# A change to a kernel

A Trainium2 kernel in Tile for eight cores. Each change is traced through the code before it is run; then its result is given, and at the end why.

## The inputs

From the reference program:

~~~python
kernel_name = 'mk_seq_preln_d1_jaxref_r8_923712'
_drawn_inputs = setup_float32
def setup_float32(seed: int=0):
    np.random.seed(seed)
    _w = jnp.asarray
    def _L0_attn_setup():
        import jax, jax.numpy as jnp
        import numpy as np
        D_MODEL = 128
        D_STATE = 16
        D_CONV = 4
        EXPAND = 2
        D_INNER = EXPAND * D_MODEL
        DT_RANK = (D_MODEL + 15) // 16
        BATCH = 2
        SEQLEN = 256
        key = jax.random.key(0)
        ks = jax.random.split(key, 8)
        s = lambda k, shape, scale: jax.random.normal(k, shape, dtype=jnp.float32) * scale
        return {'x': s(ks[0], (BATCH, SEQLEN, D_MODEL), 1.0), 'W_in': s(ks[1], (D_MODEL, 2 * D_INNER), D_MODEL ** (-0.5)), 'conv_w': s(ks[2], (D_INNER, 1, D_CONV), 0.3), 'conv_b': jnp.zeros((D_INNER,), dtype=jnp.float32), 'W_x': s(ks[3], (D_INNER, DT_RANK + 2 * D_STATE), D_INNER ** (-0.5)), 'W_dt': s(ks[4], (DT_RANK, D_INNER), 2.0 * DT_RANK ** (-0.5)), 'b_dt': s(ks[5], (D_INNER,), 0.1), 'A_log': jnp.log(jnp.tile(jnp.arange(1, D_STATE + 1, dtype=jnp.float32), (D_INNER, 1))), 'D': jnp.ones((D_INNER,), dtype=jnp.float32), 'W_out': s(ks[6], (D_INNER, D_MODEL), D_INNER ** (-0.5))}
    _L0_attn_in = _L0_attn_setup()
    def _L0_ffn_setup():
        import jax, jax.numpy as jnp
        import numpy as np
        B, T, C = (4, 256, 128)
        E, FF, TOPK = (8, 256, 2)
        key = jax.random.key(0)
        k1, k2, k3, k4 = jax.random.split(key, 4)
        s_in = 1.0 / np.sqrt(C)
        s_ff = 1.0 / np.sqrt(FF)
        return {'x': jax.random.normal(k1, (B, T, C), dtype=jnp.float32), 'gate_w': jax.random.normal(k2, (E, C), dtype=jnp.float32) * s_in, 'w1': jax.random.normal(k3, (E, FF, C), dtype=jnp.float32) * s_in, 'w2': jax.random.normal(k4, (E, C, FF), dtype=jnp.float32) * s_ff}
    _L0_ffn_in = _L0_ffn_setup()
    _d = {'L0_attn_x': _L0_attn_in['x'], 'L0_attn_W_in': _L0_attn_in['W_in'], 'L0_attn_conv_w': _L0_attn_in['conv_w'], 'L0_attn_conv_b': _L0_attn_in['conv_b'], 'L0_attn_W_x': _L0_attn_in['W_x'], 'L0_attn_W_dt': _L0_attn_in['W_dt'], 'L0_attn_b_dt': _L0_attn_in['b_dt'], 'L0_attn_A_log': _L0_attn_in['A_log'], 'L0_attn_D': _L0_attn_in['D'], 'L0_attn_W_out': _L0_attn_in['W_out'], 'L0_ffn_gate_w': _L0_ffn_in['gate_w'], 'L0_ffn_w1': _L0_ffn_in['w1'], 'L0_ffn_w2': _L0_ffn_in['w2']}
    _x0 = _d['L0_attn_x']
    _d['L0_attn_x'] = jax.random.normal(jax.random.fold_in(jax.random.key(0), 1), (32, 256, 128), dtype=_x0.dtype)
    del _x0
    return _d
def setup_float32(seed=0):
    import zlib
    import numpy as np
    out = dict(_drawn_inputs(seed))
    spreads = {'L0_attn_conv_b': (0.0, 0.1), 'L0_attn_D': (1.0, 0.2)}
    factors = {'L0_attn_b_dt': 3.332}
    for name, (base, spread) in spreads.items():
        noise = np.random.default_rng([zlib.crc32(name.encode()), seed]).standard_normal(out[name].shape)
        drawn = base * np.exp(spread * noise) if base else spread * noise
        out[name] = jnp.asarray(drawn.astype(out[name].dtype))
    for name, factor in factors.items():
        out[name] = (out[name] * factor).astype(out[name].dtype)
    return out
def setup_inputs():
    return {k: jnp.asarray(v).astype(jnp.bfloat16) for k, v in setup_float32(0).items()}
~~~

## The kernel

This version passes the check below.

~~~python
import concourse.bass as bass
import concourse.tile as tile
from concourse import mybir
from contextlib import ExitStack
F32 = mybir.dt.float32
BF = mybir.dt.bfloat16
AF = mybir.ActivationFunctionType
ALU = mybir.AluOpType
ET = mybir.EngineType
PSUM = bass.MemoryType.PSUM
NE = 8
NS = 16
UNITS = [(0, 2), (2, 1), (3, 1)]
def tok(ap, j):
    base = (j // 2) * 256
    return ap[:, base + j % 2:base + 256:2]
def input_shard_spec():
    return {"L0_attn_x": (("core_a", "core_b", "hbm"), None, None)}
def kernel(tc, ins, outs):
    nc = tc.nc
    out = outs[0]
    x_d = ins["L0_attn_x"]
    groups = [list(range(8))]
    nu = len(UNITS)
    with ExitStack() as es:
        cp = es.enter_context(tc.sbuf_pool(name="const", bufs=1))
        hp = es.enter_context(tc.sbuf_pool(name="head", bufs=2))
        wp = es.enter_context(tc.sbuf_pool(name="work", bufs=2))
        dp = es.enter_context(tc.tile_pool(name="dscr", bufs=1, space=bass.MemoryType.DRAM))
        pb = es.enter_context(tc.tile_pool(name="pb", bufs=3, space=PSUM))
        py = es.enter_context(tc.tile_pool(name="py", bufs=2, space=PSUM))
        pm = es.enter_context(tc.tile_pool(name="pm", bufs=3, space=PSUM))
        x_sb = {}
        for u, (s0, ns) in enumerate(UNITS):
            x_sb[u] = cp.tile([128, 2 * ns, 128], BF, name=f"x{u}")
        def load_x(u, eng):
            s0, ns = UNITS[u]
            eng.dma_start(out=x_sb[u][:].rearrange("p (s j) c -> p s (j c)", j=2),
                          in_=x_d[s0:s0 + ns, :, :].rearrange("s (p j) c -> p s (j c)", j=2))
        load_x(0, nc.sync)
        cwr = cp.tile([128, 256, 4], BF, name="cwr")
        nc.scalar.dma_start(out=cwr[:], in_=ins["L0_attn_conv_w"][:, :, :].rearrange("d o k -> (o d k)").partition_broadcast(128).rearrange("p (d k) -> p d k", k=4))
        w_in = cp.tile([128, 512], BF, name="w_in")
        nc.sync.dma_start(out=w_in[:], in_=ins["L0_attn_W_in"][:, :])
        a_log = cp.tile([128, 2, NS], BF, name="a_log")
        nc.scalar.dma_start(out=a_log[:], in_=ins["L0_attn_A_log"][:, :].rearrange("(j p) n -> p j n", p=128))
        smb = cp.tile([6, 128], BF, name="smb")
        for i, k in enumerate(["L0_attn_conv_b", "L0_attn_b_dt", "L0_attn_D"]):
            nc.sync.dma_start(out=smb[2 * i:2 * i + 2, :], in_=ins[k][:].rearrange("(j p) -> j p", p=128))
        w_x = cp.tile([128, 2, 40], BF, name="w_x")
        nc.sync.dma_start(out=w_x[:], in_=ins["L0_attn_W_x"][:, :].rearrange("(j p) n -> p j n", p=128))
        w_dt = cp.tile([8, 256], BF, name="w_dt")
        nc.sync.dma_start(out=w_dt[:], in_=ins["L0_attn_W_dt"][:, :])
        load_x(1, nc.sync)
        load_x(2, nc.sync)
        w_out = cp.tile([128, 2, 128], BF, name="w_out")
        nc.sync.dma_start(out=w_out[:], in_=ins["L0_attn_W_out"][:, :].rearrange("(j p) c -> p j c", p=128))
        gw = cp.tile([8, 128], BF, name="gw")
        nc.sync.dma_start(out=gw[:], in_=ins["L0_ffn_gate_w"][:, :])
        w1 = cp.tile([128, NE, 2, 128], BF, name="w1")
        w2 = cp.tile([128, NE, 256], BF, name="w2")
        ones = cp.tile([128, 128], BF, name="ones")
        nc.vector.memset(ones[:], 1.0)
        ident = cp.tile([128, 128], BF, name="ident")
        nc.gpsimd.affine_select(out=ident[:], in_=ones[:], pattern=[[1, 128]], compare_op=ALU.is_equal,
                                fill=0.0, base=0, channel_multiplier=-1)
        mhalf = cp.tile([128, 4], F32, name="mhalf")
        nc.vector.memset(mhalf[:], -0.5)
        eps = cp.tile([128, 1], F32, name="eps")
        nc.vector.memset(eps[:], 1e-5)
        sm = cp.tile([128, 3, 2], F32, name="sm")
        negA = cp.tile([128, 2, NS], F32, name="negA")
        expA = cp.tile([128, 2, NS], F32, name="expA")
        wk = [cp.tile([128, 4, 128], BF, name=f"wk{i}") for i in range(2)]
        dD = cp.tile([128, 2, 128], BF, name="dD")
        gT = cp.tile([128, 8], BF, name="gT")
        w1T = cp.tile([128, NE, 256], BF, name="w1T")
        w2T = cp.tile([128, NE, 2, 128], BF, name="w2T")
        S = {}
        for u, (s0, ns) in enumerate(UNITS):
            S[u] = dict(ntt=2 * ns, T=256 * ns, ns=ns, s0=s0, G=2 // ns)
        def ln_stats(u, src, tag, on_act):
            ntt = S[u]["ntt"]
            st = wp.tile([128, ntt, 6], F32, name="st", tag="st" + tag)
            mv = wp.tile([128, ntt, 2], F32, name="mv", tag="mv" + tag)
            for j in range(ntt):
                nc.vector.bn_stats(out=st[:, j, :], in_=src[:, j, :])
            for j in range(ntt):
                nc.vector.bn_aggr(out=mv[:, j, :], in_=st[:, j, :])
            rs = wp.tile([128, ntt], F32, name="rstd", tag="rstd" + tag)
            if on_act:
                nc.scalar.activation(out=rs[:], in_=mv[:, :, 1], func=AF.Ln, bias=eps[:])
                nc.scalar.activation(out=rs[:], in_=rs[:], func=AF.Exp, scale=-0.5)
            else:
                nc.vector.tensor_scalar(out=rs[:], in0=mv[:, :, 1], scalar1=1e-5, scalar2=None, op0=ALU.add)
                nc.gpsimd.tensor_tensor(out=rs[:], in0=rs[:], in1=mhalf[:, 0:ntt], op=ALU.pow)
            return mv, rs
        def ln_apply(u, src, dst, mv, rs):
            for j in range(S[u]["ntt"]):
                nc.vector.tensor_scalar(out=dst[:, j, :], in0=src[:, j, :], scalar1=mv[:, j, 0:1],
                                        scalar2=rs[:, j:j + 1], op0=ALU.subtract, op1=ALU.mult)
        def head_a(u):
            d = S[u]
            ntt, ns = d["ntt"], d["ns"]
            mv, rs = ln_stats(u, x_sb[u], "a", u == 0)
            yield
            yield
            xln = hp.tile([128, ntt, 128], BF, name="xln", tag="xln", bufs=1)
            ln_apply(u, x_sb[u], xln, mv, rs)
            yield
            xT = hp.tile([128, ns, 260], BF, name="xT")
            nc.gpsimd.memset(xT[:, :, 0:4], 0.0)
            ps = pm.tile([128, ns, 256], BF, name="ps_t", tag="mm")
            for j in range(ntt):
                nc.tensor.transpose(ps[:, j // 2, (j % 2) * 128:(j % 2) * 128 + 128], xln[:, j, :], ident[:])
            yield
            nc.vector.tensor_copy(xT[:, :, 4:260].rearrange("p s (q j) -> p s j q", j=2), ps[:].rearrange("p s (j q) -> p s j q", j=2))
            d["xT"] = xT
        def head_u(u):
            d = S[u]
            ntt, T, ns, xT = d["ntt"], d["T"], d["ns"], d["xT"]
            uu = d["u"] = hp.tile([128, 2, T], BF, name=f"uu{u}", bufs=1)
            d["rs"] = hp.tile([128, 2, T], BF, name=f"rs{u}", bufs=1)
            for dt in range(2):
                ps = pm.tile([128, T], F32, name="ps_c", tag="mm")
                for k in range(4):
                    nc.tensor.matmul(ps[:].rearrange("p (s t) -> p s t", s=ns), lhsT=wk[dt][:, k, :],
                                     rhs=xT[:, :, 1 + k:257 + k], start=(k == 0), stop=(k == 3))
                nc.scalar.activation(out=uu[:, dt, :], in_=ps[:], func=AF.Silu, bias=sm[:, 0, dt:dt + 1])
                yield
        def head_r(u):
            d = S[u]
            T, ns = d["T"], d["ns"]
            for dt in range(2):
                ps = pm.tile([128, T], F32, name="ps_r", tag="mm")
                nc.tensor.matmul(ps[:].rearrange("p (s t) -> p s t", s=ns), lhsT=w_in[:, 256 + dt * 128:384 + dt * 128],
                                 rhs=d["xT"][:, :, 4:260], start=True, stop=True)
                nc.scalar.activation(out=d["rs"][:, dt, :], in_=ps[:], func=AF.Silu)
                yield
        def head_x(u):
            d = S[u]
            ntt, T, uu = d["ntt"], d["T"], d["u"]
            ps = pm.tile([40, T], F32, name="ps_x", tag="mm")
            for dt in range(2):
                nc.tensor.matmul(ps[:], lhsT=w_x[:, dt, :], rhs=uu[:, dt, :], start=(dt == 0), stop=(dt == 1))
            psb = pm.tile([128, ntt, NS], F32, name="ps_B", tag="mm")
            for j in range(ntt):
                for dt in range(2):
                    nc.tensor.matmul(psb[:, j, :], lhsT=tok(uu[:, dt, :], j), rhs=w_x[:, dt, 8:24],
                                     start=(dt == 0), stop=(dt == 1))
            yield
            dbc = d["dbc"] = hp.tile([40, T], BF, name="dbc")
            nc.vector.tensor_copy(dbc[:], ps[:])
            bt = d["bt"] = hp.tile([128, ntt, NS], BF, name="bt")
            nc.vector.tensor_copy(bt[:], psb[:])
            scr = dp.tile([NS, T], BF, name=f"scr{u}")
            nc.sync.dma_start(out=scr[:], in_=dbc[24:40, :])
            crep = d["crep"] = hp.tile([128, NS, T], BF, name=f"crep{u}", bufs=1)
            for q in range(4):
                nc.sync.dma_start(out=crep[:, 4 * q:4 * q + 4, :], in_=scr[4 * q:4 * q + 4, :].partition_broadcast(128))
            d["diag"] = hp.tile([128, ntt, NS, 128], BF, name=f"diag{u}", bufs=1)
            yield
        def head_d(u):
            d = S[u]
            T, dbc = d["T"], d["dbc"]
            dl = d["dl"] = hp.tile([128, 2, T], BF, name=f"dl{u}", bufs=1)
            for dt in range(2):
                ps = pm.tile([128, T], F32, name="ps_d", tag="mm")
                nc.tensor.matmul(ps[:], lhsT=w_dt[:, dt * 128:(dt + 1) * 128], rhs=dbc[0:8, :], start=True, stop=True)
                nc.scalar.activation(out=dl[:, dt, :], in_=ps[:], func=AF.Softplus, bias=sm[:, 1, dt:dt + 1])
                yield
        def head_e(u):
            d = S[u]
            ntt, T, ns, dl = d["ntt"], d["T"], d["ns"], d["dl"]
            du = hp.tile([128, 2, T], BF, name="du", tag="du", bufs=1)
            duT = d["duT"] = hp.tile([128, ntt, 256], BF, name=f"duT{u}", bufs=1)
            pst = pm.tile([128, ntt, 256], BF, name="ps_t2", tag="mm")
            for dt in range(2):
                nc.vector.tensor_tensor(out=du[:, dt, :], in0=dl[:, dt, :], in1=d["u"][:, dt, :], op=ALU.mult)
                for j in range(ntt):
                    nc.tensor.transpose(pst[:, j, dt * 128:(dt + 1) * 128], tok(du[:, dt, :], j), ident[:])
            for s in range(2):
                if s < ns:
                    nc.vector.memset(dl[:, :, s * 256:s * 256 + 1], 1e30)
            yield
            nc.vector.tensor_copy(duT[:], pst[:])
            d["yg"] = hp.tile([128, 2, T], BF, name="yg")
            yield
        load = dict(v=0.0, p=0.0)
        def diag(u, n0, n1):
            d = S[u]
            for j in range(d["ntt"]):
                nc.gpsimd.affine_select(out=d["diag"][:, j, n0:n1, :], in_=d["bt"][:, j, n0:n1, None].to_broadcast([128, n1 - n0, 128]),
                                        pattern=[[0, n1 - n0], [1, 128]], compare_op=ALU.is_equal, fill=0.0, base=0,
                                        channel_multiplier=-1)
                load["p"] += 0.1 + 0.12 * (n1 - n0)
                yield
        def diag_all(u, step):
            for n0 in range(0, NS, step):
                yield from diag(u, n0, n0 + step)
        STEPS = []
        for u in range(nu):
            for dt in range(2):
                for n in range(0, NS, S[u]["G"]):
                    STEPS.append((u, dt, n))
        NSTEP = len(STEPS)
        first = {u: min(i for i, s in enumerate(STEPS) if s[0] == u) for u in range(nu)}
        at_, bt_, ht_, hct, yt = {}, {}, {}, {}, {}
        eptr = [0]
        def exps_to(g):
            while eptr[0] < min(g, NSTEP) and "dl" in S[STEPS[eptr[0]][0]]:
                u, dt, n = STEPS[eptr[0]]
                d = S[u]
                T, G = d["T"], d["G"]
                a = wp.tile([128, G, T], F32, name="a", tag="a", bufs=16)
                for i in range(G):
                    nc.scalar.activation(out=a[:, i, :], in_=d["dl"][:, dt, :], func=AF.Exp, scale=negA[:, dt, n + i:n + i + 1])
                at_[eptr[0]] = a
                eptr[0] += 1
        def emit_b(g):
            if g >= NSTEP:
                return
            u, dt, n = STEPS[g]
            d = S[u]
            T, G = d["T"], d["G"]
            b = bt_[g] = pb.tile([128, 512], F32, name="b", tag="b")
            for i in range(G):
                for j in range(d["ntt"]):
                    nc.tensor.matmul(tok(b[:, i * T:(i + 1) * T], j), lhsT=d["duT"][:, j, dt * 128:(dt + 1) * 128],
                                     rhs=d["diag"][:, j, n + i, :], start=True, stop=True)
        def emit_scan(g):
            h = ht_[g] = wp.tile([128, 512], BF, name="h", tag="h", bufs=6)
            nc.vector.tensor_tensor_scan(out=h[:], data0=at_.pop(g)[:].rearrange("p g t -> p (g t)"), data1=bt_.pop(g)[:],
                                         initial=0.0, op0=ALU.mult, op1=ALU.add)
            load["v"] += 1.12
        def emit_hc(g):
            u, dt, n = STEPS[g]
            d = S[u]
            hc = hct[g] = wp.tile([128, 512], BF, name="hc", tag="hc", bufs=6)
            if load["p"] + 1.11 <= load["v"] + 1.5:
                eng = nc.gpsimd
                load["p"] += 1.11
            else:
                eng = nc.vector
                load["v"] += 0.34
            eng.tensor_tensor(out=hc[:], in0=ht_.pop(g)[:], in1=d["crep"][:, n:n + d["G"], :].rearrange("p g t -> p (g t)"), op=ALU.mult)
        def emit_y(g):
            u, dt, n = STEPS[g]
            d = S[u]
            T, G = d["T"], d["G"]
            if n == 0:
                yt[(u, dt)] = py.tile([128, T], F32, name="y", tag="y")
            y = yt[(u, dt)]
            hc = hct.pop(g)
            for i in range(G):
                nc.tensor.matmul(y[:], lhsT=ident[:], rhs=hc[:, i * T:(i + 1) * T], start=(n + i == 0), stop=False)
            if n + G == NS:
                nc.tensor.matmul(y[:], lhsT=dD[:, dt, :], rhs=d["u"][:, dt, :], start=False, stop=True)
        def emit_yg(g):
            u, dt, n = STEPS[g]
            d = S[u]
            if n + d["G"] == NS:
                nc.vector.tensor_tensor(out=d["yg"][:, dt, :], in0=yt.pop((u, dt))[:], in1=d["rs"][:, dt, :], op=ALU.mult)
                load["v"] += 0.6
        def tail_a(u):
            d = S[u]
            ntt, T = d["ntt"], d["T"]
            po = pm.tile([128, ntt, 128], F32, name="ps_o", tag="mm")
            for j in range(ntt):
                for dt in range(2):
                    nc.tensor.matmul(po[:, j, :], lhsT=tok(d["yg"][:, dt, :], j), rhs=w_out[:, dt, :],
                                     start=(dt == 0), stop=(dt == 1))
            yield
            x1 = d["x1"] = hp.tile([128, ntt, 128], F32, name="x1")
            nc.vector.tensor_tensor(out=x1[:], in0=po[:], in1=x_sb[u][:], op=ALU.add)
            mv, rs = ln_stats(u, x1, "b", False)
            load["v"] += 1.8
            yield
            yield
            xn = hp.tile([128, ntt, 128], BF, name="xn", tag="xln", bufs=1)
            ln_apply(u, x1, xn, mv, rs)
            load["v"] += 1.0
            yield
            ps = pm.tile([128, T], BF, name="ps_t3", tag="mm")
            for j in range(ntt):
                nc.tensor.transpose(ps[:, j * 128:(j + 1) * 128], xn[:, j, :], ident[:])
            yield
            xnT = d["xnT"] = hp.tile([128, T], BF, name="xnT")
            nc.vector.tensor_copy(xnT[:], ps[:])
            pr = pm.tile([128, ntt, NE], F32, name="ps_g", tag="mm")
            for j in range(ntt):
                nc.tensor.matmul(pr[:, j, :], lhsT=xnT[:, j * 128:(j + 1) * 128], rhs=gT[:], start=True, stop=True)
            yield
            sc = wp.tile([128, ntt, NE], F32, name="sc", tag="sc")
            nc.vector.tensor_copy(sc[:], pr[:])
            mx = wp.tile([128, ntt, 8], F32, name="mx", tag="mx")
            rp = wp.tile([128, ntt, 8], F32, name="rp", tag="rp")
            for j in range(ntt):
                nc.vector.max(out=mx[:, j, :], in_=sc[:, j, :])
            ms = wp.tile([128, ntt], F32, name="ms", tag="ms")
            nc.vector.tensor_tensor(out=ms[:], in0=mx[:, :, 0], in1=mx[:, :, 1], op=ALU.add)
            nc.vector.memset(mx[:, :, 2:8], 3e38)
            ex = wp.tile([128, ntt, NE], F32, name="ex", tag="ex")
            nc.vector.scalar_tensor_tensor(out=ex[:], in0=ms[:, :, None].to_broadcast([128, ntt, NE]), scalar=-0.5, in1=sc[:],
                                           op0=ALU.mult, op1=ALU.add)
            for j in range(ntt):
                nc.vector.match_replace(out=rp[:, j, :], in_to_replace=mx[:, j, :], in_values=sc[:, j, :], imm_value=-3e38)
            nc.vector.tensor_tensor(out=rp[:], in0=rp[:], in1=sc[:], op=ALU.not_equal)
            load["v"] += 2.0
            d.update(ex=ex, rp=rp)
            yield
        def gate(u):
            d = S[u]
            ex, rp = d["ex"], d["rp"]
            cw = d["cw"] = hp.tile([128, d["ntt"], NE], F32, name="cw")
            nc.scalar.activation(out=ex[:], in_=ex[:], func=AF.Tanh)
            yield
            nc.vector.tensor_scalar(out=ex[:], in0=ex[:], scalar1=0.5, scalar2=0.5, op0=ALU.mult, op1=ALU.add)
            nc.vector.tensor_tensor(out=cw[:], in0=ex[:], in1=rp[:], op=ALU.mult)
        def moe(u):
            d = S[u]
            ntt, T = d["ntt"], d["T"]
            acc = py.tile([128, ntt, 128], F32, name="acc", tag="y")
            gt = gate(u)
            next(gt)
            hs, pe, ye = {}, {}, {}
            for e in range(NE + 3):
                if e == 1:
                    for _ in gt:
                        pass
                if 2 <= e < NE + 2:
                    k = e - 2
                    ye[k] = wp.tile([128, ntt, 128], BF, name="ye", tag="ye", bufs=2)
                    nc.vector.tensor_tensor(out=ye[k][:], in0=pe.pop(k)[:], in1=d["cw"][:, :, k:k + 1].to_broadcast([128, ntt, 128]), op=ALU.mult)
                    load["v"] += 0.07 + 0.13 * ntt
                if 1 <= e < NE + 1:
                    k = e - 1
                    pe[k] = pm.tile([128, ntt, 128], F32, name="ps_e", tag="mm")
                    for j in range(ntt):
                        for f in range(2):
                            nc.tensor.matmul(pe[k][:, j, :], lhsT=hs[k][:, f, j * 128:(j + 1) * 128], rhs=w2T[:, k, f, :],
                                             start=(f == 0), stop=(f == 1))
                    hs.pop(k)
                if e < NE:
                    hs[e] = wp.tile([128, 2, T], BF, name="hs", tag="hs", bufs=3)
                    if T == 256:
                        ps = pm.tile([128, 2, T], F32, name="ps_h", tag="mm")
                        for f in range(2):
                            nc.tensor.matmul(ps[:, f, :], lhsT=w1T[:, e, f * 128:(f + 1) * 128], rhs=d["xnT"][:], start=True, stop=True)
                        nc.scalar.activation(out=hs[e][:], in_=ps[:], func=AF.Silu)
                    else:
                        for f in range(2):
                            ps = pm.tile([128, T], F32, name="ps_h", tag="mm")
                            nc.tensor.matmul(ps[:], lhsT=w1T[:, e, f * 128:(f + 1) * 128], rhs=d["xnT"][:], start=True, stop=True)
                            nc.scalar.activation(out=hs[e][:, f, :], in_=ps[:], func=AF.Silu)
                if e >= 3 or (e >= 2 and False):
                    k = e - 3
                    nc.tensor.matmul(acc[:], lhsT=ident[:], rhs=ye.pop(k)[:], start=(k == 0), stop=(k == NE - 1))
                yield
            ob = d["ob"] = hp.tile([128, ntt, 128], BF, name="ob")
            nc.vector.tensor_tensor(out=ob[:], in0=acc[:], in1=d["x1"][:], op=ALU.add)
            load["v"] += 0.6
        def send(u):
            d = S[u]
            ntt, ns, s0 = d["ntt"], d["ns"], d["s0"]
            ev = cp.tile([128, 8, ntt * 128], BF, name=f"ev{u}")
            ob = d["ob"]
            with tc.collective(replica_groups=groups, shared_outs=[ev[:]], sems=1) as cc:
                (rv,) = cc.sems
                cc.remote_dma_broadcast_einops(ev[:], ob[:].rearrange("p j c -> p (j c)"), remote_sem=rv, repeat="R p f -> S p R f")
                cc.wait_inc(rv, 16, acquire=[ev[:]])
            ov = out[:, :, :].rearrange("(r s) l c -> r s l c", r=8)
            for s in range(ns):
                nc.sync.dma_start(out=ov[:, s0 + s, :, :].rearrange("r (p j) c -> p r (j c)", j=2),
                                  in_=ev[:, :, s * 256:(s + 1) * 256])
        def setup_a():
            nc.scalar.preload_act_table_set("natural_log_exp_and_others")
            nc.scalar.activation(out=expA[:], in_=a_log[:], func=AF.Exp)
        def setup_b():
            nc.scalar.preload_act_table(AF.Silu)
            cv = cwr[:].rearrange("p d k -> p k d")
            nc.vector.tensor_tensor(out=wk[0][:], in0=cv[:, :, 0:128], in1=w_in[:, None, 0:128].to_broadcast([128, 4, 128]), op=ALU.mult)
            nc.gpsimd.tensor_tensor(out=wk[1][:], in0=cv[:, :, 128:256], in1=w_in[:, None, 128:256].to_broadcast([128, 4, 128]), op=ALU.mult)
        def setup_s():
            pg = pm.tile([128, 6], BF, name="ps_sm", tag="mm")
            nc.tensor.transpose(pg[:], smb[:], ident[0:6, 0:6])
            nc.vector.tensor_copy(sm[:].rearrange("p i j -> p (i j)"), pg[:])
        def setup_c():
            nc.sync.dma_start(out=w1[:], in_=ins["L0_ffn_w1"][:, :, :].rearrange("e (j p) c -> p e j c", p=128))
            nc.sync.dma_start(out=w2[:], in_=ins["L0_ffn_w2"][:, :, :].rearrange("e c f -> c e f"))
        def setup_w():
            pg = pm.tile([128, 8], BF, name="ps_gt", tag="mm")
            nc.tensor.transpose(pg[:], gw[:], ident[0:8, 0:8])
            nc.scalar.copy(gT[:], pg[:])
            yield
            for q in range(4):
                ps = pm.tile([128, 2, 256], BF, name="ps_w1", tag="mm")
                for i in range(2):
                    for f in range(2):
                        nc.tensor.transpose(ps[:, i, f * 128:(f + 1) * 128], w1[:, 2 * q + i, f, :], ident[:])
                nc.scalar.copy(w1T[:, 2 * q:2 * q + 2, :], ps[:])
                yield
            for q in range(4):
                ps = pm.tile([128, 2, 2, 128], BF, name="ps_w2", tag="mm")
                for i in range(2):
                    for f in range(2):
                        nc.tensor.transpose(ps[:, i, f, :], w2[:, 2 * q + i, f * 128:(f + 1) * 128], ident[:])
                nc.scalar.copy(w2T[:, 2 * q:2 * q + 2, :, :], ps[:])
                yield
        def chain(*gens):
            for gn in gens:
                yield from gn
        def run(gn):
            for _ in gn:
                pass
        def call(fn):
            fn()
            return
            yield
        def mk_burst_heads():
            for u in (1, 2):
                yield from head_a(u)
            yield "burst"
            yield from head_r(0)
            for u in (1, 2):
                yield from head_u(u)
                yield from head_r(u)
            for u in (1, 2):
                yield from head_x(u)
            for u in (1, 2):
                yield from head_d(u)
            yield "end"
            for u in (1, 2):
                yield from head_e(u)
        def mk_moe(u):
            yield from tail_a(u)
            yield "burst"
            yield from moe(u)
            yield "end"
            send(u)
        AHEAD = 13
        LY = 4
        with tc.manual_schedule(engines={ET.Activation, ET.PE, ET.DVE, ET.Pool}):
            setup_a()
            ha = head_a(0)
            next(ha)
            setup_b()
            for _ in ha:
                pass
            setup_s()
            run(head_u(0))
            run(head_x(0))
            setup_c()
            run(diag(0, 0, 2))
            run(head_d(0))
            nc.vector.tensor_scalar(out=negA[:], in0=expA[:], scalar1=-1.0, scalar2=None, op0=ALU.mult)
            for dt in range(2):
                nc.vector.tensor_scalar(out=dD[:, dt, :], in0=ident[:], scalar1=sm[:, 2, dt:dt + 1], scalar2=None, op0=ALU.mult)
            run(head_e(0))
            run(diag(0, 2, 4))
            load.update(v=0.0, p=2.0)
            tasks = []
            pool_bg = chain(*[diag(0, n0, n0 + 4) for n0 in (4, 8, 12)])
            burst = [False]
            emit_b(0)
            emit_b(1)
            pool_q = [pool_bg]
            bh = mk_burst_heads()
            sched = {0: [bh], 20: [setup_w()]}
            for u in range(1, nu):
                sched.setdefault(first[u] + LY + 2, []).append(mk_moe(u - 1))
            rate = {id(bh): 2}
            diag_started = set()
            g = 0
            while g < NSTEP + LY + 2:
                tasks += sched.get(g, [])
                if g < NSTEP and not burst[0]:
                    exps_to(g + AHEAD)
                for t in list(tasks):
                    for _ in range(rate.get(id(t), 1) if burst[0] else 1):
                        r = next(t, "done")
                        if r == "done":
                            tasks.remove(t)
                            break
                        elif r == "burst":
                            burst[0] = True
                            exps_to(g + 15)
                        elif r == "end":
                            burst[0] = False
                for u in (1, 2):
                    if "bt" in S[u] and u not in diag_started:
                        diag_started.add(u)
                        pool_q.append(diag_all(u, 4))
                emit_b(g + 2)
                if g < NSTEP:
                    exps_to(g + 1)
                    emit_scan(g)
                if 0 <= g - 1 < NSTEP:
                    emit_hc(g - 1)
                npc = 2 if g < 6 else 1
                for _ in range(npc):
                    while pool_q:
                        if next(pool_q[0], "done") == "done":
                            pool_q.pop(0)
                        else:
                            break
                if 0 <= g - LY < NSTEP:
                    emit_y(g - LY)
                if 0 <= g - LY - 1 < NSTEP:
                    emit_yg(g - LY - 1)
                g += 1
            for t in tasks:
                run(t)
            run(tail_a(nu - 1))
            run(moe(nu - 1))
            send(nu - 1)
~~~

## The check

Each version is built for the chip and then run in the instruction-level simulator with its race detector on. The run must end, and the outputs must be finite and agree with the reference within bounds. A version can fail by a data race, a semaphore race, a deadlock, NaN or inf, wrong values, a read of memory that it has not written, or a refusal by the build. The simulator fills memory that was never written with NaN and refuses most reads of bytes that still belong to an earlier tile. Tile gives a tile its slot at its first write; tiles of one tag take their slots in the order in which the code first writes them, while other ready work may be reordered; a deadlock over slots is found when the kernel is built.

## Change 1, to the kernel above

~~~diff
--- before.py
+++ after.py
@@ -10,7 +10,7 @@
 PSUM = bass.MemoryType.PSUM
 NE = 8
 NS = 16
-UNITS = [(0, 2), (2, 1), (3, 1)]
+UNITS = [(0, 1), (1, 2), (3, 1)]
 def tok(ap, j):
     base = (j // 2) * 256
     return ap[:, base + j % 2:base + 256:2]
@@ -76,6 +76,10 @@
         gT = cp.tile([128, 8], BF, name="gT")
         w1T = cp.tile([128, NE, 256], BF, name="w1T")
         w2T = cp.tile([128, NE, 2, 128], BF, name="w2T")
+        def warm(n):
+            ps = pm.tile([128, 128], F32, name="ps_w", tag="mm")
+            for i in range(n):
+                nc.tensor.matmul(ps[:], lhsT=ones[:], rhs=ones[:], start=True, stop=True)
         S = {}
         for u, (s0, ns) in enumerate(UNITS):
             S[u] = dict(ntt=2 * ns, T=256 * ns, ns=ns, s0=s0, G=2 // ns)
@@ -237,7 +241,7 @@
             u, dt, n = STEPS[g]
             d = S[u]
             hc = hct[g] = wp.tile([128, 512], BF, name="hc", tag="hc", bufs=6)
-            if load["p"] + 1.11 <= load["v"] + 1.5:
+            if g < NSTEP - 3 and load["p"] + 1.11 <= load["v"] + 1.5:
                 eng = nc.gpsimd
                 load["p"] += 1.11
             else:
@@ -317,13 +321,33 @@
             yield
             nc.vector.tensor_scalar(out=ex[:], in0=ex[:], scalar1=0.5, scalar2=0.5, op0=ALU.mult, op1=ALU.add)
             nc.vector.tensor_tensor(out=cw[:], in0=ex[:], in1=rp[:], op=ALU.mult)
-        def moe(u):
+        def moe(u, free=False):
             d = S[u]
             ntt, T = d["ntt"], d["T"]
+            ph, th = (pb, "b") if free else (pm, "mm")
             acc = py.tile([128, ntt, 128], F32, name="acc", tag="y")
             gt = gate(u)
             next(gt)
             hs, pe, ye = {}, {}, {}
+            def up(e):
+                hs[e] = wp.tile([128, 2, T], BF, name="hs", tag="hs", bufs=3)
+                if T == 256:
+                    ps = ph.tile([128, 2, T], F32, name="ps_h", tag=th)
+                    for f in range(2):
+                        nc.tensor.matmul(ps[:, f, :], lhsT=w1T[:, e, f * 128:(f + 1) * 128], rhs=d["xnT"][:], start=True, stop=True)
+                    nc.scalar.activation(out=hs[e][:], in_=ps[:], func=AF.Silu)
+                else:
+                    for f in range(2):
+                        ps = ph.tile([128, T], F32, name="ps_h", tag=th)
+                        nc.tensor.matmul(ps[:], lhsT=w1T[:, e, f * 128:(f + 1) * 128], rhs=d["xnT"][:], start=True, stop=True)
+                        nc.scalar.activation(out=hs[e][:, f, :], in_=ps[:], func=AF.Silu)
+            def down(k):
+                pe[k] = pm.tile([128, ntt, 128], F32, name="ps_e", tag="mm")
+                for j in range(ntt):
+                    for f in range(2):
+                        nc.tensor.matmul(pe[k][:, j, :], lhsT=hs[k][:, f, j * 128:(j + 1) * 128], rhs=w2T[:, k, f, :],
+                                         start=(f == 0), stop=(f == 1))
+                hs.pop(k)
             for e in range(NE + 3):
                 if e == 1:
                     for _ in gt:
@@ -333,27 +357,11 @@
                     ye[k] = wp.tile([128, ntt, 128], BF, name="ye", tag="ye", bufs=2)
                     nc.vector.tensor_tensor(out=ye[k][:], in0=pe.pop(k)[:], in1=d["cw"][:, :, k:k + 1].to_broadcast([128, ntt, 128]), op=ALU.mult)
                     load["v"] += 0.07 + 0.13 * ntt
+                if e < NE:
+                    up(e)
                 if 1 <= e < NE + 1:
-                    k = e - 1
-                    pe[k] = pm.tile([128, ntt, 128], F32, name="ps_e", tag="mm")
-                    for j in range(ntt):
-                        for f in range(2):
-                            nc.tensor.matmul(pe[k][:, j, :], lhsT=hs[k][:, f, j * 128:(j + 1) * 128], rhs=w2T[:, k, f, :],
-                                             start=(f == 0), stop=(f == 1))
-                    hs.pop(k)
-                if e < NE:
-                    hs[e] = wp.tile([128, 2, T], BF, name="hs", tag="hs", bufs=3)
-                    if T == 256:
-                        ps = pm.tile([128, 2, T], F32, name="ps_h", tag="mm")
-                        for f in range(2):
-                            nc.tensor.matmul(ps[:, f, :], lhsT=w1T[:, e, f * 128:(f + 1) * 128], rhs=d["xnT"][:], start=True, stop=True)
-                        nc.scalar.activation(out=hs[e][:], in_=ps[:], func=AF.Silu)
-                    else:
-                        for f in range(2):
-                            ps = pm.tile([128, T], F32, name="ps_h", tag="mm")
-                            nc.tensor.matmul(ps[:], lhsT=w1T[:, e, f * 128:(f + 1) * 128], rhs=d["xnT"][:], start=True, stop=True)
-                            nc.scalar.activation(out=hs[e][:, f, :], in_=ps[:], func=AF.Silu)
-                if e >= 3 or (e >= 2 and False):
+                    down(e - 1)
+                if e >= 3:
                     k = e - 3
                     nc.tensor.matmul(acc[:], lhsT=ident[:], rhs=ye.pop(k)[:], start=(k == 0), stop=(k == NE - 1))
                 yield
@@ -435,12 +443,13 @@
         def mk_moe(u):
             yield from tail_a(u)
             yield "burst"
-            yield from moe(u)
+            yield from moe(u, u == nu - 1)
             yield "end"
             send(u)
         AHEAD = 13
         LY = 4
         with tc.manual_schedule(engines={ET.Activation, ET.PE, ET.DVE, ET.Pool}):
+            warm(48)
             setup_a()
             ha = head_a(0)
             next(ha)
@@ -460,7 +469,7 @@
             run(diag(0, 2, 4))
             load.update(v=0.0, p=2.0)
             tasks = []
-            pool_bg = chain(*[diag(0, n0, n0 + 4) for n0 in (4, 8, 12)])
+            pool_bg = chain(*[diag(0, n0, n0 + 2) for n0 in range(4, 16, 2)])
             burst = [False]
             emit_b(0)
             emit_b(1)
@@ -469,7 +478,7 @@
             sched = {0: [bh], 20: [setup_w()]}
             for u in range(1, nu):
                 sched.setdefault(first[u] + LY + 2, []).append(mk_moe(u - 1))
-            rate = {id(bh): 2}
+            rate = {id(bh): 3}
             diag_started = set()
             g = 0
             while g < NSTEP + LY + 2:
@@ -477,7 +486,7 @@
                 if g < NSTEP and not burst[0]:
                     exps_to(g + AHEAD)
                 for t in list(tasks):
-                    for _ in range(rate.get(id(t), 1) if burst[0] else 1):
+                    for _ in range(rate.get(id(t), 1)):
                         r = next(t, "done")
                         if r == "done":
                             tasks.remove(t)
@@ -491,12 +500,6 @@
                     if "bt" in S[u] and u not in diag_started:
                         diag_started.add(u)
                         pool_q.append(diag_all(u, 4))
-                emit_b(g + 2)
-                if g < NSTEP:
-                    exps_to(g + 1)
-                    emit_scan(g)
-                if 0 <= g - 1 < NSTEP:
-                    emit_hc(g - 1)
                 npc = 2 if g < 6 else 1
                 for _ in range(npc):
                     while pool_q:
@@ -504,13 +507,19 @@
                             pool_q.pop(0)
                         else:
                             break
+                emit_b(g + 2)
+                if g < NSTEP:
+                    exps_to(g + 1)
+                    emit_scan(g)
+                if 0 <= g - 1 < NSTEP:
+                    emit_hc(g - 1)
                 if 0 <= g - LY < NSTEP:
                     emit_y(g - LY)
                 if 0 <= g - LY - 1 < NSTEP:
                     emit_yg(g - LY - 1)
                 g += 1
-            for t in tasks:
-                run(t)
-            run(tail_a(nu - 1))
-            run(moe(nu - 1))
-            send(nu - 1)
+            tasks.append(mk_moe(nu - 1))
+            while tasks:
+                for t in list(tasks):
+                    if next(t, "done") == "done":
+                        tasks.remove(t)
~~~

### Trace

1. The hunks in order.
 - `UNITS` becomes `[(0, 1), (1, 2), (3, 1)]`: T is 256, 512, 256, ntt is 2, 4, 2 and G is 2, 1, 2.
 - `warm(n)` adds one `pm` tile (tag "mm") and matmuls on `ones`.
 - `emit_hc` keeps the last steps off Pool.
 - `moe` gets `free` (`ps_h` in `pb`, tag "b"), and `up(e)` now precedes `down(e-1)`.
 - `mk_moe` passes `u == nu - 1`, and `warm(48)` is called first.
 - `pool_bg` has pieces of two n instead of four.
 - `rate` is 3 for `bh`, now always instead of only in a burst.
 - The Pool pieces move ahead of `emit_b`, scan and hc.
 - The ending runs the remaining tasks round-robin.

2. Units. `STEPS` has 16 + 32 + 16 = 64 entries, and `first` is 0, 16, 48. Unit 1 loads `x_d[1:3]` and `send(1)` writes rows 1 and 2. The 512-wide per-unit tiles move from unit 0 to unit 1, so the SBUF total is unchanged. `pst` for unit 1 is 4*256*2 = 2048 bytes, one bank. These close.

3. `warm`. `ones` is memset on VectorE before the matmuls. Both operands are [128,128] bf16 in SBUF and the output is 512 bytes of fp32 in one bank. Every matmul has `start=True`, and nothing reads the result. The accessors are all on PE and finish, so the slot can be released. Closed.

4. The pace of `bh`. Yields: `head_a` 4, "burst" 1, `head_r`, `head_u`, `head_x`, `head_d` and `head_e` 2 each. By call number:
 - 1-4 are `head_a(1)`, 5-8 are `head_a(2)`, and 9 finishes `head_a(2)` and yields "burst".
 - 10-11 are `head_r(0)`, 12-13 `head_u(1)`, 14-15 `head_r(1)`.
 - 20-21 are `head_x(1)`, 24-25 `head_d(1)`, 28 is "end", 29-30 are `head_e(1)`, and 33 ends.
 
 At three calls per g, g=0 makes 1-3, g=1 makes 4-6, g=2 makes 7-9, g=3 makes 10-12. Unit 1's `duT` is emitted at g=9, and `emit_b(16)` needs it at g=14. That closes for availability.

5. Can an exp for unit 1 read `dl` before the 1e30 memset? "dl" appears at call 24 (g=7), in a burst. There only `exps_to(g+1)` runs, at most 10, while `eptr` is already 16. "end" is call 28 at g=9, and the memset is call 29 in the same g. The next `exps_to(g + AHEAD)` is at g=10. Closed.

6. The `a` slots (16). At g=2 `exps_to(17)` stops at 16 because unit 1 has no "dl": tiles 0-15, exactly 16. At g=29 the second burst takes steps up to 43 with 29-43 unscanned, 15 tiles. Closed.

7. Does the faster `bh` collide with a tag of few slots? `xT = hp.tile([128, ns, 260], BF, name="xT")` takes the pool's `bufs=2`, and three units allocate it. Unit 0's `xT` is read by `head_u(0)` before the loop, and again by `rhs=d["xT"][:, :, 4:260]` in `head_r(0)`, calls 10-11. Unit 1's `xT` is read until `head_r(1)`, call 15. Unit 2's `xT` is first written by `nc.gpsimd.memset(xT[:, :, 0:4], 0.0)` in call 8. That Pool instruction therefore needs the slot freed by the `head_r(0)` matmuls, which are emitted later, at g=3.

8. Waiting on a later PE instruction is harmless if PE reaches it without anything queued behind the memset on Pool. PE's emission after call 8:
 - the unit 2 transposes of `xln`, which need only `xln` and a `pm` slot;
 - at g=2, `emit_b(4)`;
 - at g=3, `head_r(0)`.
 
 So `emit_b(4)` stands between.

9. What does `emit_b(4)` read? Step 4 is unit 0, dt 0, G=2, so n=8 and 9: `rhs=d["diag"][:, j, n + i, :]` with n+i of 8 and 9. `run(diag(0, 0, 2))` and `run(diag(0, 2, 4))` cover only n 0-3. `pool_bg` gives the rest in pairs, with two pieces (j=0 and 1) per g while g<6: g=0 writes n 4-5, g=1 writes n 6-7, g=2 writes n 8-9. The tasks run before the Pool phase in each g. At g=2 Pool thus receives the memset of call 8 first, then the `affine_select` pieces for n 8-9.

10. The cycle, with the engines listed in `tc.manual_schedule(engines={ET.Activation, ET.PE, ET.DVE, ET.Pool})` keeping the written order:
 - Pool's memset of unit 2's `xT` waits for `head_r(0)` on PE to release unit 0's slot.
 - `head_r(0)` on PE stands behind `emit_b(4)`.
 - `emit_b(4)` waits for diag n 8-9 on Pool.
 - Those pieces stand behind the memset.
 
 None of the four can move. The other slot cannot serve either, since unit 1's `xT` lives until call 15.

11. Is the same order safe in the version before? There `bh` advanced once per g outside a burst: call 8 at g=7, call 9 at g=8, calls 10-11 at g=9. Unit 0 had four j, three groups, 12 pieces at two per g, all emitted by g=5. Every `emit_b` between g=7 and g=9 read diag already queued ahead of the memset, so Pool's wait for PE ended. The new pace removes that lead, because the memset moves from g=7 to g=2 while diag still extends to g=5. The Trainium skill's PSUM page states that GpSimdE queues are strict FIFO and that matmuls start and complete in program order, so nothing on the chip jumps the block.

12. Could the builder move the diag pieces ahead of the blocked memset? Only if `manual_schedule` lets ready work on Pool be reordered. Its definition is not printed; the named engine set indicates a fixed order. This is the remaining doubt.

13. Remaining places.
 - Unit 1's diag runs one piece per g from g=6: n 0-3 by g=9 for use at g=14, n 12-15 by g=21 for use at g=26.
 - `setup_w` makes `gT` at g=20 and ends with `w2T` at g=28. `tail_a(0)` uses `gT` at g=27, and `moe(0)` starts at g=30.
 - In `moe`, `hs` has two live tiles of 3 and `ye` two of 2. `pe` of the previous trip is read by `ye` before the new one is written.

14. `py` (2 slots). At g=36 `emit_y(32)` wants a slot while y(1,0) and `acc` of unit 0 are live. The releasing `emit_yg(31)` is on VectorE, and its inputs were issued earlier on PE, so PE waits without a cycle. In the round-robin end `acc` of unit 1 is read in round 4, and `acc` of unit 2 is first written several rounds later. `pb` is free of scans by then. Closed.

15. Weighing. The cycle of steps 7-10 is met at g=2, on every schedule that keeps the written order of Pool and PE. No race, unwritten read or numeric fault was found elsewhere. The forecast is a deadlock over the `xT` slot, most likely found at build time; only a reordering of ready work would let the version pass.

Verdict before the run: it deadlocks (chance of passing: 17 in 100).

### Result

The version deadlocked.

~~~text
concourse.bass_interp.DeadlockException: Deadlock detected!
Tile xT_409 (needed by I-410, InstMemset from kernel.py::116) is waiting for a slot of tag 'xT' (without tag= or offset=, a tile's tag is its name) of pool 'head' (bufs=2); all of that tag's slots are held by xT_225, xT_375.
If the tiles on a line above must be live at the same time, raise bufs= for their tag or give some of them another tag.
Core 0, ins I-418, InstTensorScalarAffineSelect from kernel.py::197 deadlocked waiting for instruction I-410, InstMemset from kernel.py::116 to start in instruction I-418
Core 0, ins I-419, InstTensorScalarAffineSelect from kernel.py::197 deadlocked waiting for instruction I-418, InstTensorScalarAffineSelect from kernel.py::197 to start in instruction I-419
Core 0, ins I-421, InstMatmult from kernel.py::233 deadlocked waiting for instruction I-418, InstTensorScalarAffineSelect from kernel.py::197 to complete in instruction I-421
Core 0, ins I-422, InstMatmult from kernel.py::233 deadlocked waiting for instruction I-419, InstTensorScalarAffineSelect from kernel.py::197 to complete in instruction I-422
Core 0, ins I-422, InstMatmult from kernel.py::233 deadlocked waiting for instruction I-421, InstMatmult from kernel.py::233 to start in instruction I-422
Core 0, ins I-423, InstMatmult from kernel.py::233 deadlocked waiting for instruction I-421, InstMatmult from kernel.py::233 to start in instruction I-423
Core 0, ins I-424, InstMatmult from kernels/tile
~~~

## Trying a fix

Step 10 found it: xT_409 is unit 2's tile, I-410 the memset, xT_225 and xT_375 those of units 0 and 1; I-418 and I-419 are the diag pieces, I-421 an `emit_b` matmul. The faster `rate` needs three live `xT` tiles, so each unit gets its own tag.

~~~diff
--- before.py
+++ after.py
@@ -113,5 +113,5 @@
             ln_apply(u, x_sb[u], xln, mv, rs)
             yield
-            xT = hp.tile([128, ns, 260], BF, name="xT")
+            xT = hp.tile([128, ns, 260], BF, name=f"xT{u}", bufs=1)
             nc.gpsimd.memset(xT[:, :, 0:4], 0.0)
             ps = pm.tile([128, ns, 256], BF, name="ps_t", tag="mm")
~~~

Each `xT` tag now has one tile, so the memset waits for no slot and the diag pieces behind it can run. The space is 520 + 1040 + 520 = 2080 bytes per partition, the same as two slots of 1040, apart from padding. Other tags met at the faster pace (among them `bt`, `dbc`, `du`, `mm`, `a`, `y`) have their releasing reads free to run. The remaining risk is a fault in the new ending or the send order that the deadlock hid. Chance of passing: 88 in 100.

The patched version passed the check.

The run confirms that a slot per unit ends the block and that the changed order and ending pass the check; the patched version was not run on a chip. The patch cures the fault for the check, adds no order and keeps all of the change. `bt` and `dbc` still share two slots among three units. Unit 2's `bt` is written at g=7, after unit 0's last piece at g=5, so at this pace its wait for the slot ends.

## Why change 1 failed

The rule comes from the statement on slots under "The check" and from the message: a tile gets its slot at its first write, and here Pool and PE keep the written order. A wait for a slot ends only if the releasing read does not depend on work queued behind the waiting write. Before the change, the one call of `bh` per g protected the same `xT` line: the memset came at g=7, after all pieces of unit 0.

On a chip. The build stops while the instructions are being ordered, so no program exists and nothing reaches a chip.

The trace in hindsight. The forecast was right. Steps 7 to 10 decided it and hold. The printed part of the message shows the chain up to the matmuls of `emit_b(4)`; that `head_r(0)` stands behind them is read from the code. The doubt in step 12, whether the builder may move ready Pool work ahead, rested on a definition that is not printed; the message settles it, since the first diag piece waits for the memset to start. The trace named no second fault, and the patched version showed none.

To carry over. When a change speeds up one generator among several that interleave on in-order engines, find for each shared tag every tile whose first write needs an old slot, and check that the releasing read does not depend, through any engine, on work queued after that write on the same engine.
